# Causal mask of the row-maximum pass moved from TensorE to VectorE, with a re-spaced attention slot schedule

A Trainium2 kernel in raw Bass, reviewed for correctness before it was run.

## The reference

~~~python
import numpy as np
import jax
import jax.numpy as jnp
def _softmax(x, axis=-1):
    return jax.nn.softmax(x, axis=axis)
def _gelu(x):
    return jax.nn.gelu(x, approximate=True)
def _silu(x):
    return jax.nn.silu(x)
def _sigmoid(x):
    return jax.nn.sigmoid(x)
def _layernorm(x, axis=-1, eps=1e-05):
    m = jnp.mean(x, axis=axis, keepdims=True)
    v = jnp.var(x, axis=axis, keepdims=True)
    return (x - m) / jnp.sqrt(v + eps)
def _scatter_add(tgt, idx, src, axis=0):
    return tgt.at[idx].add(src)
def _segment_sum(src, seg, n):
    return jax.ops.segment_sum(src, seg, n)
kernel_name = 'mk_seq_postln_d1_jaxref_r8_859f54'
def setup_inputs(seed: int=0):
    np.random.seed(seed)
    _w = jnp.asarray
    def _L0_attn_setup():
        import jax, jax.numpy as jnp
        import numpy as np
        H = 8
        D = 64
        E = 128
        def sinusoidal_pe(T, d, dtype=jnp.float32):
            pos = jnp.arange(T, dtype=jnp.float32)[:, None]
            div = jnp.exp(jnp.arange(0, d, 2, dtype=jnp.float32) * (-np.log(10000.0) / d))
            ang = pos * div
            pe = jnp.stack([jnp.sin(ang), jnp.cos(ang)], axis=-1).reshape(T, d)
            return pe.astype(dtype)
        key = jax.random.key(seed)
        k1, k2, k3 = jax.random.split(key, 3)
        B, T = (2, 256)
        x = jax.random.normal(k1, (B, T, E), dtype=jnp.float32)
        Wqkv = jax.random.normal(k2, (3 * H * D, E), dtype=jnp.float32) * (1.0 / np.sqrt(E))
        Wo = jax.random.normal(k3, (E, H * D), dtype=jnp.float32) * (1.0 / np.sqrt(H * D))
        return {'x': x, 'Wqkv': Wqkv, 'Wo': Wo}
    _L0_attn_in = _L0_attn_setup()
    def _L0_ffn_setup():
        import jax, jax.numpy as jnp
        import numpy as np
        from jax.scipy.linalg import expm
        D = 128
        E = 6
        K = 2
        H = 2 * D
        A4 = 4 * D
        NROT = 4
        LN_EPS = 1e-05
        def _xavier(key, shape):
            fan_in, fan_out = (shape[-2], shape[-1])
            lim = np.sqrt(6.0 / (fan_in + fan_out))
            return jax.random.uniform(key, shape, jnp.float32, -lim, lim)
        def _layernorm(x, g, b):
            mu = jnp.mean(x, axis=-1, keepdims=True)
            var = jnp.var(x, axis=-1, keepdims=True)
            return (x - mu) * jax.lax.rsqrt(var + LN_EPS) * g + b
        def _moe(xn, gate_w, gate_b, ew1, eb1, ew2, eb2):
            logits = xn @ gate_w + gate_b
            tw, ti = jax.lax.top_k(logits, K)
            tw = jax.nn.softmax(tw, axis=-1)
            w_full = jnp.sum(tw[..., None] * jax.nn.one_hot(ti, E, dtype=tw.dtype), axis=-2)
            h = jax.nn.gelu(jnp.einsum('bsd,edh->besh', xn, ew1) + eb1[None, :, None, :], approximate=False)
            eo = jnp.einsum('besh,ehd->besd', h, ew2) + eb2[None, :, None, :]
            return jnp.einsum('bse,besd->bsd', w_full, eo)
        def _rotate(x, gens):
            for i in range(NROT):
                x = x @ expm(gens[i])
            return x
        key = jax.random.key(seed)
        ks = jax.random.split(key, 16)
        x = jax.random.normal(ks[0], (4, 256, D), jnp.float32)
        gens_raw = _xavier(ks[1], (NROT, D, D))
        gens = 0.5 * (gens_raw - jnp.swapaxes(gens_raw, -1, -2))
        return {'x': x, 'ln_g': jnp.ones((D,), jnp.float32), 'ln_b': jnp.zeros((D,), jnp.float32), 'aw1': _xavier(ks[2], (D, A4)), 'ab1': jnp.zeros((A4,), jnp.float32), 'aw2': _xavier(ks[3], (A4, D)), 'ab2': jnp.zeros((D,), jnp.float32), 'gate_w': _xavier(ks[4], (D, E)), 'gate_b': jnp.zeros((E,), jnp.float32), 'ew1': _xavier(ks[5], (E, D, H)), 'eb1': jnp.zeros((E, H), jnp.float32), 'ew2': _xavier(ks[6], (E, H, D)), 'eb2': jnp.zeros((E, D), jnp.float32), 'gens': gens, 'gc_w': _xavier(ks[7], (2 * D, 1)), 'gc_b': jnp.zeros((1,), jnp.float32)}
    _L0_ffn_in = _L0_ffn_setup()
    _d = {'L0_attn_x': _L0_attn_in['x'], 'L0_attn_Wqkv': _L0_attn_in['Wqkv'], 'L0_attn_Wo': _L0_attn_in['Wo'], 'L0_ffn_ln_g': _L0_ffn_in['ln_g'], 'L0_ffn_ln_b': _L0_ffn_in['ln_b'], 'L0_ffn_aw1': _L0_ffn_in['aw1'], 'L0_ffn_ab1': _L0_ffn_in['ab1'], 'L0_ffn_aw2': _L0_ffn_in['aw2'], 'L0_ffn_ab2': _L0_ffn_in['ab2'], 'L0_ffn_gate_w': _L0_ffn_in['gate_w'], 'L0_ffn_gate_b': _L0_ffn_in['gate_b'], 'L0_ffn_ew1': _L0_ffn_in['ew1'], 'L0_ffn_eb1': _L0_ffn_in['eb1'], 'L0_ffn_ew2': _L0_ffn_in['ew2'], 'L0_ffn_eb2': _L0_ffn_in['eb2'], 'L0_ffn_gens': _L0_ffn_in['gens'], 'L0_ffn_gc_w': _L0_ffn_in['gc_w'], 'L0_ffn_gc_b': _L0_ffn_in['gc_b']}
    _x0 = _d['L0_attn_x']
    _d['L0_attn_x'] = jax.random.normal(jax.random.fold_in(jax.random.key(seed), 1), (1, 2048, 128), dtype=_x0.dtype)
    del _x0
    return _d
def reference(L0_attn_x, L0_attn_Wqkv, L0_attn_Wo, L0_ffn_ln_g, L0_ffn_ln_b, L0_ffn_aw1, L0_ffn_ab1, L0_ffn_aw2, L0_ffn_ab2, L0_ffn_gate_w, L0_ffn_gate_b, L0_ffn_ew1, L0_ffn_eb1, L0_ffn_ew2, L0_ffn_eb2, L0_ffn_gens, L0_ffn_gc_w, L0_ffn_gc_b):
    def _L0_attn_ref(x, Wqkv, Wo):
        import jax, jax.numpy as jnp
        import numpy as np
        H = 8
        D = 64
        E = 128
        def sinusoidal_pe(T, d, dtype=jnp.float32):
            pos = jnp.arange(T, dtype=jnp.float32)[:, None]
            div = jnp.exp(jnp.arange(0, d, 2, dtype=jnp.float32) * (-np.log(10000.0) / d))
            ang = pos * div
            pe = jnp.stack([jnp.sin(ang), jnp.cos(ang)], axis=-1).reshape(T, d)
            return pe.astype(dtype)
        B, T, _ = x.shape
        qkv = jnp.einsum('bte,fe->btf', x, Wqkv)
        qkv = qkv.reshape(B, T, H, 3 * D)
        q, k, v = jnp.split(qkv, 3, axis=-1)
        q = q.transpose(0, 2, 1, 3)
        k = k.transpose(0, 2, 1, 3)
        v = v.transpose(0, 2, 1, 3)
        pe = sinusoidal_pe(T, D, q.dtype)
        q = q + pe[None, None]
        k = k + pe[None, None]
        causal = jnp.tril(jnp.ones((T, T), dtype=bool))
        scores = jnp.einsum('bhtd,bhsd->bhts', q, k) / jnp.sqrt(jnp.asarray(D, q.dtype))
        scores = jnp.where(causal[None, None], scores, jnp.asarray(-jnp.inf, q.dtype))
        probs = jax.nn.softmax(scores, axis=-1)
        attn = jnp.einsum('bhts,bhsd->bhtd', probs, v)
        out = attn.transpose(0, 2, 1, 3).reshape(B, T, H * D)
        out = jnp.einsum('btf,ef->bte', out, Wo)
        return out
    def _L0_ffn_ref(x, ln_g, ln_b, aw1, ab1, aw2, ab2, gate_w, gate_b, ew1, eb1, ew2, eb2, gens, gc_w, gc_b):
        import jax, jax.numpy as jnp
        import numpy as np
        from jax.scipy.linalg import expm
        D = 128
        E = 6
        K = 2
        H = 2 * D
        A4 = 4 * D
        NROT = 4
        LN_EPS = 1e-05
        def _xavier(key, shape):
            fan_in, fan_out = (shape[-2], shape[-1])
            lim = np.sqrt(6.0 / (fan_in + fan_out))
            return jax.random.uniform(key, shape, jnp.float32, -lim, lim)
        def _layernorm(x, g, b):
            mu = jnp.mean(x, axis=-1, keepdims=True)
            var = jnp.var(x, axis=-1, keepdims=True)
            return (x - mu) * jax.lax.rsqrt(var + LN_EPS) * g + b
        def _moe(xn, gate_w, gate_b, ew1, eb1, ew2, eb2):
            logits = xn @ gate_w + gate_b
            tw, ti = jax.lax.top_k(logits, K)
            tw = jax.nn.softmax(tw, axis=-1)
            w_full = jnp.sum(tw[..., None] * jax.nn.one_hot(ti, E, dtype=tw.dtype), axis=-2)
            h = jax.nn.gelu(jnp.einsum('bsd,edh->besh', xn, ew1) + eb1[None, :, None, :], approximate=False)
            eo = jnp.einsum('besh,ehd->besd', h, ew2) + eb2[None, :, None, :]
            return jnp.einsum('bse,besd->bsd', w_full, eo)
        def _rotate(x, gens):
            for i in range(NROT):
                x = x @ expm(gens[i])
            return x
        residual = x
        xn = _layernorm(x, ln_g, ln_b)
        abel = jax.nn.gelu(xn @ aw1 + ab1, approximate=False) @ aw2 + ab2
        nonabel = _rotate(_moe(xn, gate_w, gate_b, ew1, eb1, ew2, eb2), gens)
        combined = jnp.concatenate([abel, nonabel], axis=-1)
        gate = jax.nn.sigmoid(combined @ gc_w + gc_b)
        mixed = abel * (1.0 - gate) + nonabel * gate
        return residual + mixed
    x = L0_attn_x
    x = _layernorm(x + _L0_attn_ref(x, L0_attn_Wqkv, L0_attn_Wo), axis=-1)
    x = _layernorm(x + _L0_ffn_ref(x, L0_ffn_ln_g, L0_ffn_ln_b, L0_ffn_aw1, L0_ffn_ab1, L0_ffn_aw2, L0_ffn_ab2, L0_ffn_gate_w, L0_ffn_gate_b, L0_ffn_ew1, L0_ffn_eb1, L0_ffn_ew2, L0_ffn_eb2, L0_ffn_gens, L0_ffn_gc_w, L0_ffn_gc_b), axis=-1)
    return x
_drawn_inputs = setup_inputs
def setup_inputs(seed=0):
    import zlib
    import numpy as np
    out = dict(_drawn_inputs(seed))
    spreads = {'L0_ffn_ln_g': (1.0, 0.2),
     'L0_ffn_ln_b': (0.0, 0.1),
     'L0_ffn_ab1': (0.0, 0.411),
     'L0_ffn_ab2': (0.0, 0.297),
     'L0_ffn_gate_b': (0.0, 0.336),
     'L0_ffn_eb1': (0.0, 0.549),
     'L0_ffn_eb2': (0.0, 0.411)}
    factors = {}
    for name, (base, spread) in spreads.items():
        noise = np.random.default_rng([zlib.crc32(name.encode()), seed]).standard_normal(out[name].shape)
        drawn = base * np.exp(spread * noise) if base else spread * noise
        out[name] = jnp.asarray(drawn.astype(out[name].dtype))
    for name, factor in factors.items():
        out[name] = (out[name] * factor).astype(out[name].dtype)
    return out
~~~

## The kernel before

This version passed the check below.

Parts that the change does not touch are left out, as marked.

~~~python
from contextlib import ExitStack
import concourse.bass as bass
from concourse import mybir
F32 = mybir.dt.float32
F32R = mybir.dt.float32r
BF16 = mybir.dt.bfloat16
I32 = mybir.dt.int32
ALU = mybir.AluOpType
ACT = mybir.ActivationFunctionType
AX = mybir.AxisListType
P = 128
T = 2048
E = 128
H = 8
D = 64
CH = 512
NC = T // CH
NT = T // P
TPC = CH // P
NEG = -1e30
LEAD = 22
PAIRS = [2 * (c + 1) for c in range(NC)]
PAIR0 = [sum(PAIRS[:c]) for c in range(NC + 1)]
NP = PAIR0[NC]
UNIT0 = [sum(TPC * (b + 1) for b in range(c)) for c in range(NC + 1)]
NU = UNIT0[NC]
EPS = 1e-5
NA = 4
NX = 6
NXB = 2
NB = NA + NX * NXB
N_SMALL = 9
N_VEC = 5 + NB
NROT = 4
SQUARINGS = 10
HALF = NROT // 2
EARLY = 5
CHOOSE = 12
CHOOSE_TANH = 9
LOGIT_BANK = (5, 7)
EARLY_FEATURES = 3
LAG = 3
RING = 4
NORM_STEPS = (3, 5, 5, 12)
LAYER1 = [P * j if j < NA else 2 * NA * P + P * (j - NA) for j in range(NB)]
LAYER2 = [NA * P + P * j if j < NA else 2 * NA * P + NX * NXB * P + P * (j - NA) for j in range(NB)]
W_COLS = 2 * NB * P
W_PARTS = 8
TURN_AT = {1: 5, 3: 6, 5: 7, 7: 8, 9: 9, 11: 10}
SQUARE_AT = {2: 5, 4: 6, 6: 7, 8: 8, 10: 9}
PRODUCT_AT = {12: 0, 13: 1, 14: 2}
FIRST_TANH_AT = 1
FIRST_WEIGHTS_AT = 3
FEATURES_AT = {0: 2, 2: 3}
LOW_AT = {1: 2, 3: 3}
LOGITS_AT, CHOOSE_AT = 4, 5
CHOOSE_STEPS = (5, 4, 0, 4)
WEIGHTS_AT = {10: 2, 12: 3}
WEIGHTS_LOW_AT = {11: 2, 13: 3}
T_ABEL, T_SPLIT, T_ROTATE, T_NONABEL, T_GATE, T_TANH, T_MIX, T_TURN, T_NORM = 1, 3, 5, 6, 7, 8, 9, 11, 12
def ln_steps(n):
    return 3 * n + 13
def chunk_of(starts, n):
    return max(c for c in range(NC) if starts[c] <= n)
def at(g, per, local):
    i, offset = g
    return i * (2 * per) + (offset * per + local)
def plus(g, n):
    return (g[0], g[1] + n)
def index(g):
    return g[0] * 2 + g[1]
def wait(eng, sem, value):
    if not isinstance(value, int) or value > 0:
        eng.wait_ge(sem, value)
PROJECT = {0: (0, 1), 6: (1, 1), 10: (2, 1), 16: (3, 1)}
OUTPUT = {5: (3, -1), 7: (0, 0), 12: (1, 0), 19: (2, 0)}
V_HIGH, V_LOW = 15, (16, 18)
DONE = {PAIR0[c + 1] + 2: (c, 0) for c in range(NC)}
def due(table, p, after, h):
    for slot, (c, ahead) in table.items():
        if (slot + after) % NP == p:
            of = h + ahead - (slot + after) // NP
            if 0 <= of < H:
                return [(c, of)]
    return []
def units(p, h):
    for n in (2 * p + LEAD, 2 * p + LEAD + 1):
        of, u = (h, n) if n < NU else (h + 1, n - NU)
        if 0 <= of < H:
            yield of, u
def unit_place(u):
    c = chunk_of(UNIT0, u)
    r, j = divmod(u - UNIT0[c], c + 1)
# ... lines 94 to 96 left out
def bank_beside(table, h, c):
    (slot, ahead), = [(s, a) for s, (of, a) in table.items() if of == c]
    pair = max((h - ahead) * NP + slot - 2, 0)
    return 1 - bank_in_turn(pair // NP, chunk_of(PAIR0, pair % NP))
def q_place(h, c):
    return (c + h % 2 if c == NC - 1 else c) * CH
def attention(nc, acc, ident, pos, qk, v_all, x, w_qkv, w_o, pe2, load_early):
    with ExitStack() as ctx:
        def sb(name, shape, dt=F32):
            return ctx.enter_context(nc.sbuf_tensor(name, shape, dt))
        def psum(name, shape, dt=F32):
            return ctx.enter_context(nc.psum_tensor(name, shape, dt))
        def sem(name):
            return ctx.enter_context(nc.semaphore(name))
# ... lines 111 to 113 left out
        wtl = sb("wtl", [P, H, 2, D], F32R)
        woh = sb("woh", [P, H, E], F32R)
        wol = sb("wol", [P, H, E], F32R)
        v1 = sb("v1", [P, 2, NT, 2 * D], F32R)
        v2 = sb("v2", [P, 2, NT, D], F32R)
        q1 = sb("q1", [P, T + CH], F32R)
        q2 = sb("q2", [P, T + CH], F32R)
        k1 = sb("k1", [P, 2, T], F32R)
        k2 = sb("k2", [P, 2, T], F32R)
        probs = sb("probs", [P, 2, 2, CH])
        probs_h = sb("probs_h", [P, 3, 2, CH], F32R)
        probs_l = sb("probs_l", [P, 2, 2, CH], F32R)
        oh = sb("oh", [P, 2, CH], F32R)
        l_rows = sb("l_rows", [P, 2, CH])
        scaled = sb("scaled", [P, CH])
        m_part = sb("m_part", [P, TPC, NC])
        m_max = sb("m_max", [P, 32])
        m_turn = sb("m_turn", [P, 32])
        l_inv = sb("l_inv", [P, CH // 32])
        ident_b = sb("ident_b", [P, P], BF16)
        mask_kq = sb("mask_kq", [P, 2 * P], BF16)
        wvh, wvl = k1[:, 1, 0:CH], k1[:, 1, CH:2 * CH]
        qk_hi, qk_lo = qk[:, 0, :], qk[:, 1, :]
        sums = slice(D, P)
        x_tok = probs[:].rearrange("p b j q -> p (b j q)").rearrange("p (n e) -> p n e", e=E)
        wq_raw = acc[:, 0:12 * P].rearrange("p (n e) -> p n e", n=12)
        wo_raw = v_all[:, 0, :, :].rearrange("p t d -> p (t d)").rearrange("p (h r d) -> p h r d", h=H, r=2)
        scores = psum("scores", [P, 2, 2, CH])
        max_ps = psum("max_ps", [P, 2, CH])
        out_ps = psum("out_ps", [P, 2, CH])
        def o_ps(h, c):
            return out_ps[:, bank_in_turn(h, c), :]
        def projected_ps(h, c):
            return out_ps[:, bank_beside(PROJECT, h, c), :]
        def output_ps(h, c):
            return out_ps[:, bank_beside(OUTPUT, h, c), :]
        names = """loaded_w_qkv loaded_w_o loaded_x loaded_positions identity_made masks_made ones_beside_v_made
            rows_beside_qk_made sum_cleared maxima_cleared setup_turned setup_high_ready setup_low_ready v_projected
            v_copied v_high_ready v_low_ready qk_projected qk_positioned qk_high_ready qk_low_ready
            max_operands_moved score_operands_moved max_scores_ready tile_max_ready row_max_ready row_max_turned
            max_row_moved scores_ready probs_ready probs_high_ready probs_low_ready pv_done
            head_out_high_ready head_out_low_ready sums_turned sums_inverted inverse_turned
            output_projected output_scaled output_added""".split()
        S = {n: sem(n) for n in names}
        block = ctx.enter_context(nc.Block())
        def group(n, hi):
            if n < 3:
                if n == 2:
                    return wvh if hi else wvl
                return (wth if hi else wtl)[:, 4 * n:4 * (n + 1), :, :].rearrange("p h s d -> p (h s d)")
            if n < 7:
                return (xh if hi else xl)[:, (n - 3) * CH:(n - 2) * CH]
            return (woh if hi else wol)[:, 4 * (n - 7):4 * (n - 6), :].rearrange("p h e -> p (h e)")
        def high(n):
            return group(n, True)
        GROUPS = 3 + 4 + 2
        @block.sync
        def _(sp):
# ... lines 172 to 183 left out
            def section(h):
                for p in range(NP):
                    for c, of in due(PROJECT, p, 1, h):
                        ks = slice(c * CH, (c + 1) * CH)
                        qs = slice(q_place(of, c), q_place(of, c) + CH)
# ... lines 189 to 191 left out
                        move(k1[0:D, of % 2, ks], qk_hi[D:P, :], "max_operands_moved")
                        move(k1[D:P, of % 2, ks], qk_hi[D:P, :], "max_operands_moved")
                        if c < NC - 1:
                            wait(sp, S["scores_ready"], (of - 1) * NP + PAIR0[c + 1])
                        else:
                            wait(sp, S["scores_ready"], (of - 2) * NP + PAIR0[c + 1])
                        move(q1[0:D, qs], qk_hi[0:D, :], "max_operands_moved")
                        sp.wait_ge(S["qk_low_ready"], of * NC + c + 1)
                        move(q1[D:P, qs], qk_lo[0:D, :], "max_operands_moved")
                        move(q2[0:D, qs], qk_hi[0:D, :], "score_operands_moved")
                        move(k2[0:D, of % 2, ks], qk_lo[D:P, :], "score_operands_moved")
                    for of, u in units(p, h):
                        c = chunk_of(UNIT0, u)
                        if u + 1 == UNIT0[c + 1]:
                            sp.wait_ge(S["row_max_turned"], of * NC + c + 1)
                            row = q2[D:D + 1, q_place(of, c):q_place(of, c) + CH].rearrange("o (r a j) -> o r a j", r=TPC, a=TPC)
                            for a in range(TPC):
                                move(row[:, :, a, :], m_turn[32 * a:32 * a + TPC, :], "max_row_moved")
            sp.wait_ge(S["rows_beside_qk_made"], 3)
            for h in range(-1, H):
                section(h)
            sp.wait_ge(S["qk_positioned"], H * NC)
            sp.wait_ge(S["max_operands_moved"], 64 * H * NC)
            sp.wait_ge(S["score_operands_moved"], 32 * H * NC)
            sp.wait_ge(S["v_low_ready"], 2 * H)
            load_early(sp)
        @block.gpsimd
        def _(pool):
            pool.memset(ident[:], 0.0).then_inc(S["identity_made"], 1)
            pool.wait_ge(S["identity_made"], 1)
            pool.affine_select(out=ident[:], in_=ident[:], compare_op=ALU.not_equal, fill=1.0, base=0,
                               pattern=[[-1, P]], channel_multiplier=1).then_inc(S["identity_made"], 1)
            pool.memset(ident_b[:], 0.0).then_inc(S["masks_made"], 1)
            pool.memset(mask_kq[:], 0.0).then_inc(S["masks_made"], 1)
            pool.wait_ge(S["masks_made"], 2)
            pool.affine_select(out=ident_b[:], in_=ident_b[:], compare_op=ALU.not_equal, fill=1.0, base=0,
                               pattern=[[-1, P]], channel_multiplier=1).then_inc(S["masks_made"], 1)
            pool.affine_select(out=mask_kq[:], in_=mask_kq[:], compare_op=ALU.is_ge, fill=NEG, base=-P,
                               pattern=[[1, 2 * P]], channel_multiplier=-1).then_inc(S["masks_made"], 1)
            pool.wait_ge(S["masks_made"], 4)
            pool.memset(q2[D:P, :].bitcast(F32), 0.0).then_inc(S["rows_beside_qk_made"], 1)
            pool.memset(k2[D:P, :, :].bitcast(F32), 0.0).then_inc(S["rows_beside_qk_made"], 1)
            pool.wait_ge(S["rows_beside_qk_made"], 2)
            pool.memset(k2[D:D + 1, :, :].bitcast(F32), 1.0).then_inc(S["rows_beside_qk_made"], 1)
            pool.wait_ge(S["rows_beside_qk_made"], 3)
            for b in range(2):
                pool.memset(v1[:, b, :, D:2 * D].bitcast(F32), 1.0).then_inc(S["ones_beside_v_made"], 1)
            pool.wait_ge(S["sum_cleared"], 1)
            def section(h):
                for p in range(NP):
                    if 0 <= h < H:
                        n = h * NP + p
                        c = chunk_of(PAIR0, p)
                        lo = CH // 2 if p == PAIR0[c + 1] - 1 else 0
                        wait(pool, S["probs_high_ready"], n + 1)
                        wait(pool, S["pv_done"], n - 1)
                        pool.tensor_tensor(probs_l[:, p % 2, :, lo:CH], probs[:, p % 2, :, lo:CH],
                                           probs_h[:, n % 3, :, lo:CH], ALU.subtract).then_inc(S["probs_low_ready"], 1)
                    for c, of in due(OUTPUT, p, 0, h):
                        qs = slice(c * CH, (c + 1) * CH)
                        pool.wait_ge(S["output_scaled"], of * NC + c + 1)
                        wait(pool, S["output_added"], of * NC + c)
                        pool.tensor_tensor(acc[:, qs], acc[:, qs], scaled[:], ALU.add).then_inc(S["output_added"], 1)
            for h in range(H + 1):
                section(h)
        @block.scalar
        def _(act):
# ... lines 259 to 261 left out
            def section(h):
                for p in range(NP):
                    for c, of in due(DONE, p, 0, h):
                        act.wait_ge(S["pv_done"], of * NP + PAIR0[c + 1])
                        wait(act, S["output_projected"], of * NC + c - 1)
                        act.activation(oh[0:D, c % 2, :], o_ps(of, c)[0:D, :], ACT.Copy).then_inc(S["head_out_high_ready"], 1)
                    for c, of in due(PROJECT, p, 1, h):
                        n = of * NC + c
                        act.wait_ge(S["qk_positioned"], n + 1)
                        wait(act, S["max_operands_moved"], 64 * n)
                        wait(act, S["score_operands_moved"], 32 * n)
                        act.activation(qk_hi, projected_ps(of, c), ACT.Copy).then_inc(S["qk_high_ready"], 1)
                    if 0 <= h < H:
# ... lines 275 to 286 left out
                        act.activation(v_all[:, :, p, :], scores[:, p % 4 // 2, p % 2, :].rearrange("p (h d) -> p h d", h=H),
                                       ACT.Copy).then_inc(S["v_copied"], 1)
                    if p == V_HIGH and 0 <= h + 1 < H:
                        wait(act, S["pv_done"], h * NP)
                        act.wait_ge(S["v_copied"], NT)
                        act.activation(v1[:, (h + 1) % 2, :, 0:D], v_all[:, h + 1, :, :], ACT.Copy).then_inc(S["v_high_ready"], 1)
            for h in range(-1, H + 1):
                section(h)
        @block.vector
        def _(dve):
            for n in range(GROUPS):
                dve.wait_ge(S["setup_high_ready"], n + 1)
                dve.tensor_tensor(group(n, False), scores[:, n % 4 // 2, n % 2, :], high(n), ALU.subtract).then_inc(S["setup_low_ready"], 1)
            dve.memset(acc[:], 0.0).then_inc(S["sum_cleared"], 1)
            dve.memset(m_max[:], 0.0).then_inc(S["maxima_cleared"], 1)
            dve.wait_ge(S["maxima_cleared"], 1)
            def section(h):
                for p in range(NP):
                    for c, of in due(DONE, p, 0, h):
                        n = of * NC + c
                        wait(dve, S["output_scaled"], n - 1)
                        dve.wait_ge(S["pv_done"], of * NP + PAIR0[c + 1])
                        dve.transpose(l_rows[sums, c % 2, :], o_ps(of, c)[sums, :]).then_inc(S["sums_turned"], 1)
                        dve.wait_ge(S["head_out_high_ready"], n + 1)
                        wait(dve, S["output_projected"], n - 1)
                        dve.tensor_tensor(oh[D:P, c % 2, :], o_ps(of, c)[0:D, :], oh[0:D, c % 2, :], ALU.subtract).then_inc(S["head_out_low_ready"], 1)
                    for c, of in due(PROJECT, p, 1, h):
                        n = of * NC + c
                        dve.wait_ge(S["qk_high_ready"], n + 1)
                        wait(dve, S["max_operands_moved"], 64 * n)
                        wait(dve, S["score_operands_moved"], 32 * n)
                        dve.tensor_tensor(qk_lo, projected_ps(of, c), qk_hi, ALU.subtract).then_inc(S["qk_low_ready"], 1)
                    for c, of in due(DONE, p, 1, h):
                        n = of * NC + c
                        dve.wait_ge(S["sums_turned"], n + 1)
                        wait(dve, S["inverse_turned"], n)
                        for rows in (slice(0, D), sums):
                            dve.reciprocal(l_inv[rows, :], l_rows[sums, c % 2, :].rearrange("p (b j) -> p b j", j=32)[:, :, 0]).then_inc(S["sums_inverted"], 1)
                        dve.wait_ge(S["sums_inverted"], 2 * (n + 1))
                        dve.transpose(l_rows[:, c % 2, :].rearrange("p (b j) -> p b j", j=32),
                                      l_inv[:].unsqueeze(2).to_broadcast([P, CH // 32, 32])).then_inc(S["inverse_turned"], 1)
                    for of, u in units(p, h):
                        c, r, j, width = unit_place(u)
                        if u == UNIT0[c]:
                            wait(dve, S["row_max_ready"], of * NC + c)
                        dve.wait_ge(S["max_scores_ready"], of * NU + u + 1)
                        dve.tensor_reduce(m_part[:, r, j:j + 1], max_ps[:, u % 2, 0:width], AX.X, ALU.max).then_inc(S["tile_max_ready"], 1)
                        if u + 1 == UNIT0[c + 1]:
                            n = of * NC + c
                            dve.wait_ge(S["tile_max_ready"], of * NU + u + 1)
                            wait(dve, S["row_max_turned"], n)
                            dve.tensor_reduce(m_max[:, 0:TPC], m_part[:, :, 0:c + 1], AX.X, ALU.max, negate=True).then_inc(S["row_max_ready"], 1)
                            dve.wait_ge(S["row_max_ready"], n + 1)
                            wait(dve, S["max_row_moved"], 64 * n)
                            dve.transpose(m_turn[:], m_max[:]).then_inc(S["row_max_turned"], 1)
                    for c, of in due(OUTPUT, p, 0, h):
                        n = of * NC + c
                        dve.wait_ge(S["output_projected"], n + 1)
                        dve.wait_ge(S["inverse_turned"], n + 1)
                        wait(dve, S["output_added"], n)
                        dve.tensor_tensor(scaled[:], output_ps(of, c), l_rows[:, c % 2, :], ALU.mult).then_inc(S["output_scaled"], 1)
                    for c, of in due(PROJECT, p, 0, h):
                        dve.wait_ge(S["qk_projected"], of * NC + c + 1)
                        dve.tensor_tensor(projected_ps(of, c), projected_ps(of, c), pos[:, c * CH:(c + 1) * CH], ALU.add).then_inc(S["qk_positioned"], 1)
                    if p in V_LOW and 0 <= h + 1 < H:
                        b, part = (h + 1) % 2, V_LOW.index(p)
                        ts = slice(part * NT // 2, (part + 1) * NT // 2)
# ... lines 354 to 359 left out
        def _(pe):
# ... lines 361 to 386 left out
                    last = pe.matmul(scores[:, n % 4 // 2, n % 2, :], a[:, ts], w, start=(k == 0), stop=(k == 2))
                last.then_inc(S["v_projected"], 1)
            def project(h, c):
                xs = slice(c * CH, (c + 1) * CH)
                for k, (w, a) in enumerate(((wth, xh), (wth, xl), (wtl, xh))):
                    last = pe.matmul(projected_ps(h, c), w[:, h, :, :].rearrange("p s d -> p (s d)"), a[:, xs], start=(k == 0), stop=(k == 2))
                last.then_inc(S["qk_projected"], 1)
            def maximum(h, u):
                c, r, j, width = unit_place(u)
                if u == UNIT0[c]:
                    pe.wait_ge(S["max_operands_moved"], 64 * (h * NC + c + 1))
                wait(pe, S["tile_max_ready"], h * NU + u - 1)
                n = max(width, 2 * P)
                ks = slice(j * CH, j * CH + n)
                tile = q_place(h, c) + r * P
                last = pe.matmul(max_ps[:, u % 2, 0:n], q1[:, tile:tile + P], k1[:, h % 2, ks], start=True, stop=(j < c))
                if j == c:
                    last = pe.matmul(max_ps[:, u % 2, width - P:width], mask_kq[:, P:2 * P], ident_b[:], start=False, stop=True)
                last.then_inc(S["max_scores_ready"], 1)
            def output(h, c):
                pe.wait_ge(S["head_out_low_ready"], h * NC + c + 1)
                for part, w in enumerate((woh, wol)):
                    last = pe.matmul(output_ps(h, c), w[:, h, :], oh[:, c % 2, :], start=(part == 0), stop=(part == 1))
                last.then_inc(S["output_projected"], 1)
            def score_pair(h, p):
                c = chunk_of(PAIR0, p)
                b = h % 2
                if p == PAIR0[c]:
                    pe.wait_ge(S["max_row_moved"], 64 * (h * NC + c + 1))
                    pe.wait_ge(S["score_operands_moved"], 32 * (h * NC + c + 1))
                wait(pe, S["probs_high_ready"], h * NP + p - 1)
                for j in range(2):
                    kb = 2 * (p - PAIR0[c]) + j
                    diag = kb - TPC * c
                    lo = P * min(diag, 2) if diag > 0 else 0
                    ks = slice(kb * P, (kb + 1) * P)
                    qs = slice(q_place(h, c) + lo, q_place(h, c) + CH)
                    into = scores[:, p % 2, j, lo:CH]
                    pe.matmul(into, k1[:, b, ks], q1[:, qs], start=True, stop=False)
                    last = pe.matmul(into, k2[:, b, ks], q2[:, qs], start=False, stop=(diag < 0))
                    if diag >= 0:
                        m0 = 0 if diag == 3 else P
                        last = pe.matmul(scores[:, p % 2, j, (diag + 1) * P - (2 * P - m0):(diag + 1) * P], ident_b[:],
                                         mask_kq[:, m0:2 * P], start=False, stop=True)
                last.then_inc(S["scores_ready"], 1)
            held = {0: (), 1: ()}
# ... lines 433 to 436 left out
            def pv_pair(h, p):
# ... lines 438 to 444 left out
                for j in range(2):
                    kb = 2 * (p - PAIR0[c]) + j
                    diag = kb - TPC * c
                    lo = P * min(diag, 2) if diag > 0 else 0
                    hi_v = v1[:, h % 2, kb, :]
# ... lines 450 to 456 left out
            def section(h):
                for p in range(NP):
                    if 0 <= h < H:
                        score_pair(h, p)
                    for of, u in units(p, h):
                        maximum(of, u)
                    for c, of in due(OUTPUT, p, 0, h):
                        take_bank(bank_beside(OUTPUT, of, c), ("output_scaled", of * NC + c + 1))
                        output(of, c)
                    for c, of in due(PROJECT, p, 0, h):
                        take_bank(bank_beside(PROJECT, of, c), ("qk_low_ready", of * NC + c + 1))
                        project(of, c)
                    if h < 0 and p < NT:
                        project_v(p)
                    if p >= 2 and 0 <= h < H:
                        pv_pair(h, p - 2)
                    if p < 2 and h > 0:
                        pv_pair(h - 1, NP - 2 + p)
            pe.wait_ge(S["masks_made"], 4)
            section(-1)
            pe.wait_ge(S["ones_beside_v_made"], 2)
            pe.wait_ge(S["rows_beside_qk_made"], 3)
            for h in range(H + 1):
                section(h)
def layer_norm(dve, sem, base, src, dst, buf, n):
    stats, mean_var, s, pause = buf
    var, half, guess, t, bits = (s[:, i, 0:n] for i in range(5))
    if not isinstance(base, int) or base > 0:
        dve.wait_ge(sem, base)
    for i in range(n):
        dve.bn_stats(stats[:, i, :], src[:, i, :]).then_inc(sem, 1)
        yield
    dve.wait_ge(sem, base + n)
    dve.memset(pause, 0.0).then_inc(sem, 1)
# ... lines 491 to 495 left out
    dve.wait_ge(sem, base + 2 * n)
    dve.tensor_scalar(var, mean_var[:, 0:n, 1], EPS, None, ALU.add).then_inc(sem, 1)
    yield
    base = base + 2 * n
# ... lines 500 to 502 left out
    dve.wait_ge(sem, base + 2)
    dve.tensor_scalar(guess.bitcast(I32), bits.bitcast(I32), -1, 0x5F3759DF, ALU.mult, ALU.add).then_inc(sem, 1)
    yield
    for k in range(3):
# ... lines 507 to 512 left out
        dve.wait_ge(sem, base + 5 + 3 * k)
        dve.scalar_tensor_tensor(guess, half, 1.5, guess, ALU.add, ALU.mult).then_inc(sem, 1)
        yield
    dve.wait_ge(sem, base + 12)
# ... lines 517 to 520 left out
class Early:
# ... lines 522 to 531 left out
    def load(self, sp, x, ln_g, ln_b, aw1, ab1, aw2, ab2, gate_w, gate_b, ew1, eb1, ew2, eb2, gens, gc_w, gc_b):
        S = self.sems
# ... lines 534 to 545 left out
        A, X = NA * P, NX * NXB * P
# ... lines 547 to 551 left out
def feed_forward(nc, early, acc, ident, eb2, out):
    with ExitStack() as ctx:
        def sb(name, shape, dt=F32):
            return ctx.enter_context(nc.sbuf_tensor(name, shape, dt))
        def sem(name):
            return ctx.enter_context(nc.semaphore(name))
# ... lines 558 to 613 left out
        ps = ctx.enter_context(nc.psum_tensor("ps_ffn", [P, 8, CH], F32))
# ... lines 615 to 626 left out
        S = {n: sem("ffn_" + n) for n in names}
# ... lines 628 to 638 left out
        def _(sp):
# ... lines 640 to 643 left out
            for c in range(NC):
                sp.wait_ge(S["last_norm_steps"], ln_steps(TPC) * (c + 1))
                sp.dma_start(o_v[:, TPC * c:TPC * (c + 1), :], y2[:, TPC * c:TPC * (c + 1), :]).then_inc(S["output_stored"], 16)
            sp.wait_ge(S["output_stored"], 16 * NC)
        PART = W_COLS // W_PARTS
        @block.gpsimd
        def _(pool):
# ... lines 651 to 654 left out
            pool.wait_ge(S["generator_scaled"], 2)
            pool.tensor_tensor(series[:], series[:], half_eye[:].unsqueeze(1).to_broadcast([P, NROT, P]), ALU.add).then_inc(S["series_steps"], 1)
            for h in range(2):
                hs = half(h)
                pool.wait_ge(S["series_steps"], h + 1)
                pool.wait_ge(S["generator_square_taken"], 2 * (h + 1))
                pool.tensor_tensor(series[:, hs, :], series[:, hs, :], e_turn[:, hs, :], ALU.add).then_inc(S["series_steps"], 1)
            pool.tensor_tensor(pick[:], ident[:, 0:NX].unsqueeze(2).to_broadcast([P, NX, P]),
                               ident[:, 32:32 + NX].unsqueeze(2).to_broadcast([P, NX, P]), ALU.add).then_inc(S["pick_made"], 1)
            pool.memset(before[:], 1.0).then_inc(S["before_made"], 1)
            pool.wait_ge(S["before_made"], 1)
            pool.affine_select(out=before[:], in_=before[:], compare_op=ALU.is_gt, fill=0.0, base=0,
                               pattern=[[1, NX], [-1, NX]], channel_multiplier=0).then_inc(S["before_made"], 1)
            for k in range(W_PARTS):
                cols = slice(k * PART, (k + 1) * PART)
                pool.wait_ge(S["weights_high_ready"], k + 1)
                pool.tensor_tensor(w_lo[:, cols], w_raw[:, cols], w_hi[:, cols], ALU.subtract).then_inc(S["weights_low_ready"], 1)
            def section(c, first=False):
                for j in range(NB):
                    if first and j + 1 == min(PRODUCT_AT):
                        pool.wait_ge(S["squared_exponential_taken"], 2 * SQUARINGS)
                        pool.tensor_tensor(e_last[:], e_sum[:, NROT - 1, :], ident[:], ALU.add).then_inc(S["last_exponential_ready"], 1)
                    if j < NA:
                        pool.wait_ge(S["dense_high_ready"], c * NA + (j + 1))
# ... lines 679 to 687 left out
        def _(act):
# ... lines 689 to 742 left out
            def high(c, j):
# ... lines 744 to 746 left out
                act.activation(hid_hi[:, r, :], hid[:, r, :], ACT.Copy).then_inc(S["hidden_high_ready"], 1)
            def section(c, cur, prev, first=False, second=False):
                for j in range(NB):
                    if cur:
# ... lines 751 to 804 left out
        def _(dve):
            dve.memset(eb2_rows[:], 0.0).then_inc(S["eb2_cleared"], 1)
            dve.memset(wt[64:P, :].bitcast(F32), 0.0).then_inc(S["weights_cleared"], 1)
            def residual(c):
                dve.wait_ge(S["attention_turned"], c + 1)
                dve.tensor_tensor(u[:, TPC * c:TPC * (c + 1), :], ps[:, c, :].rearrange("p (t e) -> p t e", e=E),
                                  x_in[:, TPC * c:TPC * (c + 1), :], ALU.add).then_inc(S["residual_ready"], 1)
            def norms(h):
                n = NT // 2
# ... lines 814 to 820 left out
            def add_gate_bias(h):
                n = NT // 2
                dve.wait_ge(S["logits_ready"], 2 * h + 2)
                dve.tensor_tensor(logits[:, tiles(h), :],
                                  ps[:, LOGIT_BANK[h], h * n * NX:(h + 1) * n * NX].rearrange("p (t e) -> p t e", e=NX),
                                  gb.unsqueeze(1).to_broadcast([P, n, NX]), ALU.add).then_inc(S["logits_biased"], 1)
            def choose(h):
                n, ts, base = NT // 2, tiles(h), CHOOSE * h
# ... lines 829 to 841 left out
                dve.wait_ge(S["choice_steps"], base + 3)
                dve.tensor_tensor(gt[:], gt[:], eq[:], ALU.add).then_inc(S["choice_steps"], 1)
                yield
                dve.wait_ge(S["choice_steps"], base + 4)
                dve.tensor_reduce(rank[:], gt[:], AX.X, ALU.add).then_inc(S["choice_steps"], 1)
                yield
                dve.wait_ge(S["choice_steps"], base + 5)
# ... lines 849 to 856 left out
                dve.wait_ge(S["choice_steps"], base + 8)
                dve.tensor_reduce(gap[:, ts], chosen[:], AX.X, ALU.add).then_inc(S["choice_steps"], 1)
                yield
                dve.wait_ge(S["gap_tanh_ready"], h + 1)
# ... lines 861 to 896 left out
            dve.tensor_tensor(eb2_lo[:], eb2_rows[:], eb2_hi[:], ALU.subtract).then_inc(S["expert_weights_low_ready"], 1)
            def section(c, cur, prev, first=False, second=False):
                rest, choice = norms(1), choose(1)
                for j in range(NB):
# ... lines 901 to 933 left out
                    if prev and j == T_MIX:
# ... lines 935 to 940 left out
                        dve.wait_ge(S["mix_steps"], base + 1)
                        dve.scalar_tensor_tensor(ps[:, 7, :], ps[:, 7, :], 1.0, delta[:], ALU.add, ALU.mult).then_inc(S["mix_steps"], 1)
                        dve.wait_ge(S["mix_steps"], base + 2)
                        wait(dve, S["mixed_turned"], c - 1)
                        dve.scalar_tensor_tensor(mixed[:], ps[:, 7, :], 0.5, abel[:], ALU.mult, ALU.add).then_inc(S["mix_steps"], 1)
                    if prev and j == T_NORM:
                        dve.wait_ge(S["mixed_turned"], c)
                        ts = bass.ds((c - 1) * TPC, TPC)
                        wait(dve, S["last_norm_steps"], ln_steps(TPC) * (c - 1))
                        dve.scalar_tensor_tensor(last_sum[:], y1[:, ts, :], 2.0, ps[:, 6, :].rearrange("p (t e) -> p t e", e=E),
                                                 ALU.mult, ALU.add).then_inc(S["second_residual_ready"], 1)
                        dve.wait_ge(S["second_residual_ready"], c)
                        norm = layer_norm(dve, S["last_norm_steps"], ln_steps(TPC) * (c - 1), last_sum[:], y2[:, ts, :], ln_buf, TPC)
# ... lines 954 to 962 left out
        def _(pe):
# ... lines 964 to 1045 left out
            def layer2(c, j):
# ... lines 1047 to 1057 left out
                last.then_inc(S["second_layer_done"], 1)
            def section(c, cur, prev, first=False, second=False):
                for j in range(NB):
                    if cur:
# ... lines 1062 to 1066 left out
                        if j >= NA and (j - NA) % NXB == 0:
# ... lines 1068 to 1070 left out
                            wait(pe, S["hidden_weighted"], c * (NB - NA) + NXB * (e - 1))
                            pe.matmul(ps[:, 2 + e % 2, :], pick[:, e, :], chunk(wt, c), start=True, stop=True).then_inc(S["expert_weight_spread"], 1)
                    if first and j == NA + LAG:
                        pe.wait_ge(S["logits_biased"], 1)
# ... lines 1075 to 1091 left out
                    if first and j in PRODUCT_AT:
# ... lines 1093 to 1098 left out
                        pe.matmul(product(0)[:, 0, :], e_turn[:, NROT - 2 - k, :], rot[:, k - 1, :] if k else e_last[:],
                                  start=True, stop=True).then_inc(S["rotation_multiplied"], 1)
                    if prev and j < LAG:
                        layer2(c - 1, NB - LAG + j)
                        if j == LAG - 1:
                            pe.matmul(ps[:, 5, :], eb2_hi[:], chunk(wt, c - 1), start=False, stop=False)
                            pe.matmul(ps[:, 5, :], eb2_lo[:], chunk(wt, c - 1), start=False, stop=True).then_inc(S["moe_summed"], 1)
                    if prev and j == T_ROTATE:
                        pe.wait_ge(S["rotation_low_ready"], 1)
# ... lines 1108 to 1117 left out
                    if prev and j == T_GATE:
                        pe.wait_ge(S["nonabel_ready"], c)
                        pe.matmul(ps[:, 7, :], gc_wide[:, 1, :], nonabel[:], start=False, stop=True).then_inc(S["gate_summed"], 1)
                    if prev and j == T_TURN:
                        pe.wait_ge(S["mix_steps"], 3 * c)
# ... lines 1123 to 1138 left out
def transformer_block(nc, x, w_qkv, w_o, ln_g, ln_b, aw1, ab1, aw2, ab2, gate_w, gate_b, ew1, eb1, ew2, eb2,
                      gens, gc_w, gc_b, pe2, out):
    ffn_arrays = (x, ln_g, ln_b, aw1, ab1, aw2, ab2, gate_w, gate_b, ew1, eb1, ew2, eb2, gens, gc_w, gc_b)
    with ExitStack() as ctx:
        def sb(name, shape, dt=F32):
            return ctx.enter_context(nc.sbuf_tensor(name, shape, dt))
# ... lines 1145 to 1149 left out
        loaded = {name: ctx.enter_context(nc.semaphore(name)) for name in ("early_x_loaded", "early_generators_loaded",
# ... lines 1151 to 1154 left out
_INS = ["L0_attn_x", "L0_attn_Wqkv", "L0_attn_Wo", "L0_ffn_ln_g", "L0_ffn_ln_b", "L0_ffn_aw1", "L0_ffn_ab1",
# ... lines 1156 to 1164 left out
def kernel(**inputs):
# ... lines 1166 to 1171 left out
    args = [nc.dram_tensor(name, a.shape, F32, kind="ExternalInput").ap() for name, a in arrays.items()]
    args.append(nc.dram_tensor("out", (1, T, E), F32, kind="ExternalOutput").ap())
# ... lines 1174 to 1177 left out
~~~

## The change

The row-maximum pass used to add the causal mask with an extra TensorE matmul on every diagonal unit. The change drops that matmul. VectorE instead adds an fp32 mask to the 128-column diagonal block, collects the four blocks of a chunk in `m_diag`, and reduces them together once per chunk. One projection slot and two of the slots of the softmax-sum inversions move to spread VectorE's load.

~~~diff
--- before.py
+++ after.py
@@ -71,11 +71,12 @@
     return g[0] * 2 + g[1]
 def wait(eng, sem, value):
     if not isinstance(value, int) or value > 0:
         eng.wait_ge(sem, value)
-PROJECT = {0: (0, 1), 6: (1, 1), 10: (2, 1), 16: (3, 1)}
+PROJECT = {0: (0, 1), 6: (1, 1), 11: (2, 1), 16: (3, 1)}
 OUTPUT = {5: (3, -1), 7: (0, 0), 12: (1, 0), 19: (2, 0)}
 V_HIGH, V_LOW = 15, (16, 18)
+INVERT = {3: (3, -1), 5: (0, 0), 10: (1, 0), 16: (2, 0)}
 DONE = {PAIR0[c + 1] + 2: (c, 0) for c in range(NC)}
 def due(table, p, after, h):
     for slot, (c, ahead) in table.items():
         if (slot + after) % NP == p:
@@ -125,9 +126,11 @@
         probs_l = sb("probs_l", [P, 2, 2, CH], F32R)
         oh = sb("oh", [P, 2, CH], F32R)
         l_rows = sb("l_rows", [P, 2, CH])
         scaled = sb("scaled", [P, CH])
-        m_part = sb("m_part", [P, TPC, NC])
+        m_part = sb("m_part", [P, TPC, NC + 1])
+        m_diag = sb("m_diag", [P, TPC, P])
+        mask_qk = sb("mask_qk", [P, P])
         m_max = sb("m_max", [P, 32])
         m_turn = sb("m_turn", [P, 32])
         l_inv = sb("l_inv", [P, CH // 32])
         ident_b = sb("ident_b", [P, P], BF16)
@@ -149,9 +152,9 @@
             return out_ps[:, bank_beside(OUTPUT, h, c), :]
         names = """loaded_w_qkv loaded_w_o loaded_x loaded_positions identity_made masks_made ones_beside_v_made
             rows_beside_qk_made sum_cleared maxima_cleared setup_turned setup_high_ready setup_low_ready v_projected
             v_copied v_high_ready v_low_ready qk_projected qk_positioned qk_high_ready qk_low_ready
-            max_operands_moved score_operands_moved max_scores_ready tile_max_ready row_max_ready row_max_turned
+            max_operands_moved score_operands_moved max_scores_ready tile_max_ready diagonal_max_ready row_max_ready row_max_turned
             max_row_moved scores_ready probs_ready probs_high_ready probs_low_ready pv_done
             head_out_high_ready head_out_low_ready sums_turned sums_inverted inverse_turned
             output_projected output_scaled output_added""".split()
         S = {n: sem(n) for n in names}
@@ -222,14 +225,17 @@
             pool.affine_select(out=ident[:], in_=ident[:], compare_op=ALU.not_equal, fill=1.0, base=0,
                                pattern=[[-1, P]], channel_multiplier=1).then_inc(S["identity_made"], 1)
             pool.memset(ident_b[:], 0.0).then_inc(S["masks_made"], 1)
             pool.memset(mask_kq[:], 0.0).then_inc(S["masks_made"], 1)
-            pool.wait_ge(S["masks_made"], 2)
+            pool.memset(mask_qk[:], 0.0).then_inc(S["masks_made"], 1)
+            pool.wait_ge(S["masks_made"], 3)
+            pool.affine_select(out=mask_qk[:], in_=mask_qk[:], compare_op=ALU.is_ge, fill=NEG, base=0,
+                               pattern=[[-1, P]], channel_multiplier=1).then_inc(S["masks_made"], 1)
             pool.affine_select(out=ident_b[:], in_=ident_b[:], compare_op=ALU.not_equal, fill=1.0, base=0,
                                pattern=[[-1, P]], channel_multiplier=1).then_inc(S["masks_made"], 1)
             pool.affine_select(out=mask_kq[:], in_=mask_kq[:], compare_op=ALU.is_ge, fill=NEG, base=-P,
                                pattern=[[1, 2 * P]], channel_multiplier=-1).then_inc(S["masks_made"], 1)
-            pool.wait_ge(S["masks_made"], 4)
+            pool.wait_ge(S["masks_made"], 6)
             pool.memset(q2[D:P, :].bitcast(F32), 0.0).then_inc(S["rows_beside_qk_made"], 1)
             pool.memset(k2[D:P, :, :].bitcast(F32), 0.0).then_inc(S["rows_beside_qk_made"], 1)
             pool.wait_ge(S["rows_beside_qk_made"], 2)
             pool.memset(k2[D:D + 1, :, :].bitcast(F32), 1.0).then_inc(S["rows_beside_qk_made"], 1)
@@ -298,9 +304,11 @@
                 dve.wait_ge(S["setup_high_ready"], n + 1)
                 dve.tensor_tensor(group(n, False), scores[:, n % 4 // 2, n % 2, :], high(n), ALU.subtract).then_inc(S["setup_low_ready"], 1)
             dve.memset(acc[:], 0.0).then_inc(S["sum_cleared"], 1)
             dve.memset(m_max[:], 0.0).then_inc(S["maxima_cleared"], 1)
-            dve.wait_ge(S["maxima_cleared"], 1)
+            dve.memset(m_part[:], NEG).then_inc(S["maxima_cleared"], 1)
+            dve.wait_ge(S["maxima_cleared"], 2)
+            dve.wait_ge(S["masks_made"], 6)
             def section(h):
                 for p in range(NP):
                     for c, of in due(DONE, p, 0, h):
                         n = of * NC + c
@@ -315,9 +323,9 @@
                         dve.wait_ge(S["qk_high_ready"], n + 1)
                         wait(dve, S["max_operands_moved"], 64 * n)
                         wait(dve, S["score_operands_moved"], 32 * n)
                         dve.tensor_tensor(qk_lo, projected_ps(of, c), qk_hi, ALU.subtract).then_inc(S["qk_low_ready"], 1)
-                    for c, of in due(DONE, p, 1, h):
+                    for c, of in due(INVERT, p, 0, h):
                         n = of * NC + c
                         dve.wait_ge(S["sums_turned"], n + 1)
                         wait(dve, S["inverse_turned"], n)
                         for rows in (slice(0, D), sums):
@@ -329,14 +337,22 @@
                         c, r, j, width = unit_place(u)
                         if u == UNIT0[c]:
                             wait(dve, S["row_max_ready"], of * NC + c)
                         dve.wait_ge(S["max_scores_ready"], of * NU + u + 1)
-                        dve.tensor_reduce(m_part[:, r, j:j + 1], max_ps[:, u % 2, 0:width], AX.X, ALU.max).then_inc(S["tile_max_ready"], 1)
+                        if j < c:
+                            dve.tensor_reduce(m_part[:, r, 2 + j:3 + j], max_ps[:, u % 2, :], AX.X, ALU.max).then_inc(S["tile_max_ready"], 1)
+                        elif r == 0:
+                            dve.tensor_tensor(m_diag[:, r, :], max_ps[:, u % 2, 0:P], mask_qk[:], ALU.add).then_inc(S["tile_max_ready"], 1)
+                        else:
+                            dve.tensor_tensor(m_diag[:, r, :], max_ps[:, u % 2, width - P:width], mask_qk[:], ALU.add)
+                            dve.tensor_reduce(m_part[:, r, 1:2], max_ps[:, u % 2, 0:width - P], AX.X, ALU.max).then_inc(S["tile_max_ready"], 1)
                         if u + 1 == UNIT0[c + 1]:
                             n = of * NC + c
                             dve.wait_ge(S["tile_max_ready"], of * NU + u + 1)
+                            dve.tensor_reduce(m_part[:, :, 0], m_diag[:], AX.X, ALU.max).then_inc(S["diagonal_max_ready"], 1)
+                            dve.wait_ge(S["diagonal_max_ready"], n + 1)
                             wait(dve, S["row_max_turned"], n)
-                            dve.tensor_reduce(m_max[:, 0:TPC], m_part[:, :, 0:c + 1], AX.X, ALU.max, negate=True).then_inc(S["row_max_ready"], 1)
+                            dve.tensor_reduce(m_max[:, 0:TPC], m_part[:, :, 0:c + 2], AX.X, ALU.max, negate=True).then_inc(S["row_max_ready"], 1)
                             dve.wait_ge(S["row_max_ready"], n + 1)
                             wait(dve, S["max_row_moved"], 64 * n)
                             dve.transpose(m_turn[:], m_max[:]).then_inc(S["row_max_turned"], 1)
                     for c, of in due(OUTPUT, p, 0, h):
@@ -398,11 +414,9 @@
                 wait(pe, S["tile_max_ready"], h * NU + u - 1)
                 n = max(width, 2 * P)
                 ks = slice(j * CH, j * CH + n)
                 tile = q_place(h, c) + r * P
-                last = pe.matmul(max_ps[:, u % 2, 0:n], q1[:, tile:tile + P], k1[:, h % 2, ks], start=True, stop=(j < c))
-                if j == c:
-                    last = pe.matmul(max_ps[:, u % 2, width - P:width], mask_kq[:, P:2 * P], ident_b[:], start=False, stop=True)
+                last = pe.matmul(max_ps[:, u % 2, 0:n], q1[:, tile:tile + P], k1[:, h % 2, ks], start=True, stop=True)
                 last.then_inc(S["max_scores_ready"], 1)
             def output(h, c):
                 pe.wait_ge(S["head_out_low_ready"], h * NC + c + 1)
                 for part, w in enumerate((woh, wol)):
@@ -471,9 +485,9 @@
                     if p >= 2 and 0 <= h < H:
                         pv_pair(h, p - 2)
                     if p < 2 and h > 0:
                         pv_pair(h - 1, NP - 2 + p)
-            pe.wait_ge(S["masks_made"], 4)
+            pe.wait_ge(S["masks_made"], 6)
             section(-1)
             pe.wait_ge(S["ones_beside_v_made"], 2)
             pe.wait_ge(S["rows_beside_qk_made"], 3)
             for h in range(H + 1):
~~~

## The check

The check is the build for the chip, then a run in the instruction-level simulator with its race detector on. The run must end, and the outputs must be finite and agree with the reference within bounds. The ways it can end:

A. it passes
B. a data race: two accesses to the same memory (SBUF, PSUM or DRAM) that nothing orders, a PSUM bank conflict among them
C. a semaphore race: a wait that different increments can meet, or an increment or clear that is not ordered with a wait and can change what the wait sees
D. deadlock or hang: instructions wait on each other for ever, whether the build finds the cycle, the simulator stops, or the run times out
E. NaN or inf turns up in an output or on the way
F. wrong values: finite, but they differ from the reference by more than the check allows
G. a read of memory that was never written or still holds another tile's data, or an access out of bounds
H. the build refuses the kernel: no space, an operand or instruction that the hardware rules do not allow, or a check of the builder such as low-precision accumulation
I. the chip stops the program with an error

## The review, before the run

Constants used: NP = 20, PAIR0 = [0,2,6,12,20], UNIT0 = [0,4,12,24,40], NU = 40.

**Least trusted: the add without an increment.** For r > 0 on the diagonal, `dve.tensor_tensor(m_diag[:, r, :], ...)` has no `then_inc`. Only the following `tensor_reduce` raises `tile_max_ready`.
- Two accesses rely on that later increment. PE's refill of the `max_ps` bank waits `tile_max_ready` for `h * NU + u - 1`. The `m_diag` reduction waits for `of * NU + u + 1`.
- Both are sound if VectorE completes in order. The Trainium skill's PSUM page calls its queue strict FIFO.
- The old kernel already relies on in-order completion on PE, where only `last` carries the increment for several matmuls. A detector that needed one signal per VectorE instruction would report a race here.

**Counts.** Each unit still raises `tile_max_ready` exactly once in all three branches, so PE's waits keep their meaning. `masks_made` gets three memsets, a wait for 3, then three selects. Pool, PE and DVE all wait for 6. `maxima_cleared` gets two increments and a wait for 2. `diagonal_max_ready` rises once per chunk and is waited for at n + 1.

**Reuse of `m_part` and `m_diag`.** The first unit of a chunk waits `row_max_ready` for `of * NC + c`. That follows the previous chunk's last reduction, which itself waited for the `m_diag` reduction. Chunks end at units 3, 11, 23 and 39, each the second unit of its slot, and the guard always runs before a new write.

**Contents of `m_part`.** Slot 0 is the diagonal, slot 1 the in-chunk columns to its left, and slots 2..c+1 the earlier chunks. The largest index is 2 + 2 = 4, within NC + 1 = 5. The final reduction reads `0:c + 2`, exactly the filled range. For r = 0, slot 1 is never rewritten and keeps NEG from the memset. All four rows of `m_diag` are rewritten in every chunk before they are read.

**Mask.** `base=0, pattern=[[-1, P]], channel_multiplier=1, is_ge` keeps p − i ≥ 0. The partition is the query (q1 is stationary) and the free axis is the key, so keys at or before the query survive. This agrees with `mask_kq`. A finite score plus −1e30 stays finite.

**PSUM reads.** Off-diagonal units read 512 columns, all written since their width is CH. For r = 0, PE writes 256 columns and VectorE reads 128. One matmul with start and stop both true is a complete group. Each VectorE add takes one PSUM input.

**PROJECT slot 10 → 11.** `bank_beside` looks at pair 9 instead of 8, both chunk 2, so the bank is unchanged. In section −1 the pair clamps to 0 as before.
- The low part now falls in slot 12, where OUTPUT of chunk 1 takes the same bank. PE waits `qk_low_ready` there. DVE issues the low part before its units and OUTPUT, and depends on ACT's slot-12 copy and DVE's own slot-11 add. There is no cycle, and chunk 1 already runs this pattern at slots 6, 7 and 7.
- Chunk 2's maxima begin at slot 15, after the slot-12 moves. The `scores_ready` wait for pair 11 is met by slot 11.

**INVERT.** DONE runs at 2, 4, 8, 14; INVERT at 3, 5, 10, 16; OUTPUT at 5, 7, 12, 19. Each inversion lies between its producer and its consumer, and n rises monotonically. `l_rows` alternates by c % 2, and the DONE write waits `output_scaled`. `l_inv` is guarded by `inverse_turned`.

**Space.** About 2.6 KB more per partition. The visible attention buffers plus the outer ones, with hidden shapes inferred from use, come to roughly 207,000 bytes. The SBUF page gives about 208 KiB usable, so it fits. PSUM stays at 8 banks. One more semaphore makes about 42 here.

**Shapes.** `m_part[:, :, 0]` is [P, 4] with a stride of 5, matching the reduction of [P, 4, 128].

Chances: A 86%, B 6%, C 1%, D 2%, E 0.5%, F 2%, G 0.5%, H 2%, I 0%.
Forecast: A.

## The result

The version passed the check. It also gave the right result on a Trainium2 chip.

## Which parts matter

Each of these was run through the same check:

- the change without its part at lines 226 to 231 (from `pool.wait_ge(S["masks_made"], 2)`) of the kernel before: deadlocked ("DeadlockException: Deadlock detected! / simulate(): machine quiescent with 50 timeline(s) still parked — deadlock: /   core 0 I-1143: parked on SemWait { wait: SyncWait { sync_type: semaphore, id: 117, ant_name: Some("v_projected"), wait_mode: sem_ge_imm, wait_value: Some(1), wait_reg: None }, receive_overhead_ns: 8 }")
- the change without its part at lines 333 to 338 (from `dve.tensor_reduce(m_part[:, r, j:j + 1], max_ps[:, u % 2, 0:width], AX`) of the kernel before: passed the check
- the change without its part at lines 402 to 475 (from `last = pe.matmul(max_ps[:, u % 2, 0:n], q1[:, tile:tile + P], k1[:, h `) of the kernel before: passed the check

## Why

**The mask handshake.** Pool raises `masks_made` six times: three memsets, then three selects after `pool.wait_ge(S["masks_made"], 3)`. Pool, PE and DVE all wait for 6.

The run without the part at lines 226 to 231 shows what a mismatch costs. There Pool has two memsets and two selects, so the semaphore stops at 4. PE's `pe.wait_ge(S["masks_made"], 6)` stands before `section(-1)`. `project_v`, which raises `v_projected`, is called inside that section. The reported wait for `v_projected` at 1 is therefore downstream of PE, and PE is held by two increments that no instruction left in Pool's stream supplies. DVE's own wait for 6 cannot be met either.

**The wait on PE is not the only guard.** Without the part at lines 402 to 475, PE waits only for 4 and still uses `ident_b` and `mask_kq` in the maximum pass, and that passed. The printed lines give a second path:
- DVE waits for 6 before its sections.
- DVE's sections raise `qk_low_ready`, and SP waits on that before moving `q1[D:P, qs]`.
- `maximum` needs all four moves of the chunk: `pe.wait_ge(S["max_operands_moved"], 64 * (h * NC + c + 1))`.

**The two-instruction unit.** For r > 0 on the diagonal, the add into `m_diag` carries no increment, and the reduction after it raises `tile_max_ready`. That keeps one increment per unit. PE's `wait(pe, S["tile_max_ready"], h * NU + u - 1)` therefore still means that unit u − 2, the last user of the same `max_ps` bank, is finished. The full version passed with the race detector on, so the later increment was accepted as covering the add. An increment on both instructions would have run the count ahead and let PE refill a bank too early (not run).

**The shared buffers.** The `m_diag` reduction follows a wait for the chunk's last unit. The final reduction follows `diagonal_max_ready` at n + 1. The next chunk's first unit waits for `row_max_ready` at `of * NC + c`, so neither buffer is overwritten while still needed. No unit writes slot 1 of `m_part` for r = 0, and `dve.memset(m_part[:], NEG)` alone makes it readable. Without that memset, and with the wait for 2 on `maxima_cleared` lowered to match, the final reduction would read unwritten memory (not run).

**The numbers.** Without the part at lines 333 to 338, DVE takes the maximum straight from `max_ps` while PE adds no mask, so the row maximum also covers later keys of the diagonal block. That passed. The row maximum is only a shift: it enters the scores through the row at partition D of `q2` and the ones row of `k2`, and the division by the row sums cancels it as long as the exponentials neither overflow nor vanish. The causal mask that decides the result stays in `score_pair`. The run without the part at lines 402 to 475 adds the mask twice, about −2e30, which is still finite.

**The slots.** Each INVERT slot (3, 5, 10, 16) lies after its DONE slot (2, 4, 8, 14) and before its OUTPUT slot (5, 7, 12, 19). Semaphores still order the accesses. Moving PROJECT from 10 to 11 keeps the same bank, since pairs 8 and 9 are both in chunk 2.

**Not settled.** Both no mask and a double mask in the maximum pass met the bounds. A pass therefore does not prove the direction of `mask_qk` or the layout of `m_part`; only the code does. No run left out the slot changes, and the pass says nothing about speed.

## On a chip

The simulator's acceptance of the add without an increment leaves open whether PE's refill could touch the `max_ps` bank while VectorE still reads it, which the Trainium skill's "PSUM — Partial Sum Buffer" page says raises an error and mostly gives wrong reads. This version also gave the right result on a Trainium2 chip. That page calls VectorE's queue strict FIFO and says engine-attached increments fire on completion, which supports the ordering; nothing shown measures this pair of instructions.

## The review in hindsight

The forecast was right. The deciding step was the count of `tile_max_ready`, "each unit still raises `tile_max_ready` exactly once in all three branches", together with the six increments of `masks_made` against the waits for 6. The deadlock in the run without the Pool part bears out the second count.

There is one real gap. Under "Mask" the review checked direction and finiteness as if the result hung on them. It did not say that the row maximum cancels in the softmax, although `score_pair` keeps its own mask and the row of `k2` at partition D is set to ones. That would have suggested before any run that the check is nearly blind to the mask in this pass, and that a small error there need not fail.

The step from a strict FIFO queue to in-order completion was an inference. The pass supports it for this kernel.

## What to carry to other kernels

When a setup step gains instructions on a shared semaphore, recount every increment and every wait on every engine: in the run without the Pool part, two missing increments stopped the whole kernel. When one instruction of a unit becomes two, check that waits written in units keep their meaning. Here one increment on the last instruction does that, and it rests on both instructions running in order on VectorE and on the second not reading what the first wrote. Before resting on a pass, ask whether the check can see the changed value at all. A softmax shift cancels while the exponentials stay in range, so here the run without a mask in the maximum pass passed.
